# A change to a kernel

A Trainium2 kernel in raw Bass for eight cores. Each change is traced through the code before it is run; then its result is given, and at the end why.

## The kernel

This version passes the check below. Parts that the changes do not touch are left out, as marked.

~~~python
import math
import numpy as np
import ml_dtypes
import concourse.bass as bass
import concourse.mybir as mybir
from concourse.bass_utils import run_bass_kernel_spmd
F32 = mybir.dt.float32
BF16 = mybir.dt.bfloat16
I32 = mybir.dt.int32
AF = mybir.ActivationFunctionType
ALU = mybir.AluOpType
AX = mybir.AxisListType
S = 2048
DM = 2048
H = 16
NOPE = 128
RD = 64
VD = 128
QL = 768
KVL = 512
HID = 5632
NQ = 1024
NT = 16
SCALE = float(1.0 / math.sqrt(192.0))
LN_EPS = 1e-5
RMS_EPS = 1e-6
MAGIC = 8388608.0
# ... lines 28 to 36 stand in the diff
LOOK = 3
ROOT_BITS = float(0x1FBD1DF5)
C_HI = 6.28125
C_MID = float(np.float32(2 * np.pi - C_HI))
C_LO = float(np.float64(2 * np.pi) - np.float64(C_HI) - np.float64(np.float32(C_MID)))
INV2PI = float(1.0 / (2 * np.pi))
LOG1E4_32 = float(np.log(10000.0) / 32.0)
class Count:
    def __init__(self, nc, name, table):
        self.guard = nc.semaphore(name)
        self.h = self.guard.__enter__()
        self.name, self.table, self.n = name, table, 0
    def up(self, *key, by=1):
        self.n += by
        self.table[(self.name,) + key] = self.n
        return self.h, by
    def dma(self, *key):
        return self.up(*key, by=16)
    def also(self, *key):
        self.table[(self.name,) + key] = self.n
    def at(self, *key):
        return self.h, self.table.get((self.name,) + key, 1)
    def now(self):
        return self.h, self.n
class Alloc:
# ... lines 62 to 74 left out
    def ps(self, name, shape, dt=F32):
        return self.put(name, self.nc.psum_tensor("%s__%d" % (name, self.k), shape, dt))
    def free(self, *names):
        for name in sorted(names, key=lambda n: -self.order[n]):
            self.guards.pop(name).__exit__(None, None, None)
            self.order.pop(name)
class Mem:
    pass
def dram(nc):
# ... lines 84 to 86 left out
    d.x_own = inp("x_own", [NQ, DM])
    d.x_oth = inp("x_oth", [NQ, DM])
# ... lines 89 to 98 left out
    d.w_o = inp("w_o", [H * VD, DM])
    d.wg = inp("wg", [NH, 128, DM], I32)
    d.s_gate_t = inp("s_gate_t", [128, NH])
    d.wu = inp("wu", [NH, 128, DM], I32)
    d.s_up_t = inp("s_up_t", [128, NH])
    d.wd = inp("wd", [4, 11, 128, 2048], I32)
    d.s_down_b = inp("s_down_b", [128, DM])
    d.y_out = nc.dram_tensor("y", [NQ, DM], F32, kind="ExternalOutput").ap()
    d.x1_scr = nc.dram_tensor("x1_scr", [NQ, DM], F32, kind="Internal").ap()
    return d
def memory(nc):
    al, m = Alloc(nc), Mem()
    m.al = al
    sb, ps = al.sb, al.ps
    def at(name, shape, dt, kb):
        return nc.alloc_sbuf_tensor_at(name, shape, dt, offset=BASE + int(kb * 1024))
# ... lines 115 to 120 left out
    m.sgate_c = sb("sgate_c", [128, NH], F32)
    m.sup_c = sb("sup_c", [128, NH], F32)
# ... lines 123 to 133 left out
    m.bnd = sb("bnd", [16, NQ], BF16)
    m.kvn = [sb("kvn%d" % i, [128, KVL + RD], BF16) for i in range(2)]
    m.x = [at("x%d" % i, [128, DM], F32, 8 * i if i < 4 else 140 + 8 * (i - 4)) for i in range(6)]
    m.ta, m.tk, m.t1, m.t2 = [at("trig%d" % i, [128, NT, 32], F32, 32 + 2 * i) for i in range(4)]
# ... lines 138 to 142 left out
    m.wo_sb = at("wo_sb", [128, 16, DM], BF16, 0)
    m.kvT = at("kvT", [128, 4, S], BF16, 64)
    m.kpe = at("kpe", [65, S], BF16, 80)
    m.cqT = at("cqT", [128, 6, NQ], BF16, 84)
    m.cos = at("cos", [128, NT, 32], F32, 96)
    m.sin = at("sin", [128, NT, 32], F32, 98)
    m.wcq = at("wcq", [128, 16, QL], BF16, 100)
    m.wq = [at("wq%d" % i, [128, 6, 1024], BF16, 100 + 12 * i) for i in range(3)]
    m.wuv = at("wuv", [128, 4, H * VD], BF16, 124)
    m.h = [at("h%d" % i, [128, DM], BF16, 164 + 4 * i) for i in range(2)]
    m.hT = [at("hT%d" % i, [128, 16, 128], BF16, 172 + 4 * i) for i in range(2)]
    m.gkv = at("gkv", [128, KVL], F32, 198)
    m.wkvr = at("wkvr", [128, 16, KVL + RD], BF16, 180)
    m.qa = at("qa", [128, 32, 32], F32, 152)
    m.qb = at("qb", [128, 32, 32], F32, 156)
    m.qr = [at("qr%d" % i, [128, H, 2, 32], BF16, 160 + 2 * i) for i in range(2)]
    m.qrs = [at("qrs%d" % i, [128, H, RD], BF16, 164 + 2 * i) for i in range(2)]
    m.qsq = [at("qsq%d" % i, [128, 512], BF16, 96 + 2 * i) for i in range(2)]
    m.q = at("q", [128, H, NQ], BF16, 136)
    m.qpe = at("qpe", [65, H, NQ], BF16, 168)
    m.kno = [at("kno%d" % i, [128, S], BF16, 84 + 4 * i) for i in range(KRING)]
    m.p = [at("p%d" % i, [128, 512], BF16, 108 + i) for i in range(4)]
    m.rec = [at("rec%d" % i, [128, 512], F32, 112 + 2 * i) for i in range(2)]
    m.ksq = at("ksq", [128, S], BF16, 116)
    m.kpe_sq = at("kpe_sq", [64, S], BF16, 120)
# ... lines 168 to 182 stand in the diff
    m.ps_cq = ps("ps_cq", [128, 1024])
    m.ps_t = ps("ps_t", [128, 8, 128], BF16)
    al.free("ps_t", "ps_cq", "ps_v1", "ps_v0", "ps_kv", "ps_h")
    m.ps_nq = ps("ps_nq", [128, 1024])
    m.ps_q = [ps("ps_q%d" % i, [128, 512]) for i in range(2)]
    m.ps_qp = ps("ps_qp", [128, 32, 32])
    m.ps_qt = ps("ps_qt", [64, 16, 128], BF16)
    al.free("ps_qt", "ps_qp")
    m.ps_q += [ps("ps_q%d" % i, [128, 512]) for i in (2, 3)]
    m.ps_k = [ps("ps_k%d" % i, [128, 512]) for i in range(2)]
    al.free("ps_k1", "ps_k0", "ps_q3", "ps_q2", "ps_q1", "ps_q0", "ps_nq")
    m.ps_s = [ps("ps_s%d" % i, [128, 512]) for i in range(3)]
    m.ps_cx = [ps("ps_cx%d" % i, [128, 512]) for i in range(2)]
    m.ps_sm = [ps("ps_sm%d" % i, [128, 512]) for i in range(2)]
    m.ps_f = ps("ps_f", [128, 512])
    al.free("ps_f", "ps_sm1", "ps_sm0", "ps_cx1", "ps_cx0", "ps_s2", "ps_s1", "ps_s0")
# ... lines 199 to 209 stand in the diff
    def __init__(self, nc, table):
        self.every = []
        def c(name):
            self.every.append(Count(nc, name, table))
            return self.every[-1]
        self.pe, self.dve, self.act, self.pool = c("pe_done"), c("dve_done"), c("act_done"), c("pool_done")
        self.pos_in, self.gkv_in, self.small = c("pos_in"), c("gkv_in"), c("small_in")
        self.x_in = [c("x_in%d" % i) for i in range(6)]
        self.xr_in = [c("xr_in%d" % i) for i in range(2)]
        self.wkvr_in = [c("wkvr_in%d" % i) for i in range(4)]
        self.wcq_in = [c("wcq_in%d" % i) for i in range(4)]
        self.wuv_in = c("wuv_in")
        self.wq_in = [c("wq_in%d" % i) for i in range(3)]
        self.wuk_in = [c("wuk_in%d" % i) for i in range(2)]
        self.bound_in = c("bound_in")
        self.wo_in = [c("wo_in%d" % i) for i in range(16)]
        self.x1_out = [c("x1_out0"), c("x1_out1")]
        self.stg_in = [c("stg_in%d" % i) for i in range(STG)]
        self.s_down_in = c("s_down_in")
        self.x1_in = [c("x1_in%d" % i) for i in range(4)]
        self.y_out = [c("y_out%d" % i) for i in range(4)]
    def leave(self):
# ... lines 232 to 263 left out
def sync_program(e, d, m, s):
    def rows(n):
        src = d.x_oth if n < 8 else d.x_own
        e.dma_start(out=m.x[x_slot(n)][:, :], in_=src[(n % 8) * 128:(n % 8 + 1) * 128, :]).then_inc(*s.x_in[x_slot(n)].dma(n))
    rows(0)
    e.dma_start(out=m.pos[:, :], in_=d.pos).then_inc(*s.pos_in.dma("positions"))
    rows(1)
    e.dma_start(out=m.gkv[:, :], in_=d.g_kv_b).then_inc(*s.gkv_in.dma("g kv"))
    for n in range(2, NT):
        if 4 <= n < 8:
            e.wait_ge(*s.act.at("h", n - 4))
        elif n >= 10:
            e.wait_ge(*s.act.at("h", n - 2))
        rows(n)
        if n == 5:
            for out_t, in_t in ((m.second[:, :], d.second), (m.gq[:, :], d.g_q_b),
                                (m.sgate_c[:, :], d.s_gate_t), (m.sup_c[:, :], d.s_up_t)):
                e.dma_start(out=out_t, in_=in_t).then_inc(*s.small.dma("constants"))
    for h in range(H):
        e.wait_ge(*s.dve.at("bound", h))
        e.dma_start(out=m.qpe[64:65, h, :], in_=m.bnd[h:h + 1, :]).then_inc(*s.bound_in.dma(h))
    sync_second(e, d, m, s)
def gpsimd_program(e, d, m, s):
# ... lines 287 to 293 left out
    for i in range(4):
        e.dma_start(out=m.wkvr[:, 4 * i:4 * i + 4, :], in_=d.w_kvr[:, 4 * i:4 * i + 4, :]).then_inc(*s.wkvr_in[i].dma("kvr"))
    e.wait_ge(*s.pe.at("kv", 0))
    for i in range(4):
        e.dma_start(out=m.wcq[:, 4 * i:4 * i + 4, :], in_=d.w_cq[:, 4 * i:4 * i + 4, :]).then_inc(*s.wcq_in[i].dma("cq"))
    e.wait_ge(*s.pe.at("kv", 5))
    e.dma_start(out=m.wuv[:, :, :], in_=d.w_uv).then_inc(*s.wuv_in.dma("uv"))
    e.wait_ge(*s.pe.at("projected", NT - 1))
    e.dma_start(out=m.wq[0][:, :, :], in_=d.w_uq_pe).then_inc(*s.wq_in[0].dma("pe"))
    e.dma_start(out=m.wq[1][:, :, :], in_=d.w_uq_no[0, :, :, :]).then_inc(*s.wq_in[1].dma("no", 0))
    e.wait_ge(*s.pe.at("v", 63))
    e.dma_start(out=m.wq[2][:, :, :], in_=d.w_uq_no[1, :, :, :]).then_inc(*s.wq_in[2].dma("no", 1))
    qa = m.qa[:, :, :].rearrange("p (h two) f -> p h two f", two=2)
    qb = m.qb[:, :, :].rearrange("p (h two) f -> p h two f", two=2)
    for t in range(8):
        b = t % 2
        e.wait_ge(*s.dve.at("q products", t))
        if t >= 2:
            e.wait_ge(*s.pe.at("q turned", t - 2))
            e.wait_ge(*s.act.at("q pe squares", t - 2))
        e.tensor_tensor(m.qr[b][:, :, 0, :], qa[:, :, 0, :], qb[:, :, 1, :], ALU.subtract).then_inc(*pool.up("q lower", t))
        e.tensor_tensor(m.qr[b][:, :, 1, :], qa[:, :, 1, :], qb[:, :, 0, :], ALU.add).then_inc(*pool.up("q rotated", t))
    e.wait_ge(*s.pe.at("q pe", 7))
    for g in range(2):
        e.dma_start(out=m.wuk[g][:, :, :], in_=d.w_uk[g, :, :, :]).then_inc(*s.wuk_in[g].dma(g))
    def key_squares(h, n):
# ... lines 320 to 322 left out
        sl = slice(n * 512, (n + 1) * 512)
        e.tensor_tensor(m.ksq[:, sl], m.kno[h % KRING][:, sl], m.kno[h % KRING][:, sl], ALU.mult).then_inc(*pool.up("k squares", h, n))
# ... lines 325 to 327 left out
    for i in range(NU + 2):
        if i < NU and is_masked(i):
            a0 = start_of(i)
            e.wait_ge(*s.act.at("exp", i))
            e.tensor_tensor(m.p[i % 4][:, a0:a0 + 64], m.p[i % 4][:, a0:a0 + 64], m.mask[:, :], ALU.mult).then_inc(*pool.up("masked", i))
        if i >= 4 and key_step(i - 4) is not None:
            key_squares(head_of(i - 4) + LOOK, key_step(i - 4))
        if i >= 2 and (i - 2) % UNITS == 20:
            h = head_of(i - 2)
            if h:
                e.wait_ge(*s.pe.at("values", h * UNITS - 1))
                e.dma_start(out=m.wo_sb[:, h - 1, :], in_=d.w_o[(h - 1) * 128:h * 128, :]).then_inc(*s.wo_in[h - 1].dma("o"))
            if h in (3 - LOOK, 7 - LOOK):
                g = 2 if h == 3 - LOOK else 3
                e.wait_ge(*s.pe.at("k", 4 * g - 5, 3))
                e.dma_start(out=m.wuk[g % 2][:, :, :], in_=d.w_uk[g, :, :, :]).then_inc(*s.wuk_in[g % 2].dma(g))
    e.wait_ge(*s.pe.at("values", NU - 1))
    e.dma_start(out=m.wo_sb[:, H - 1, :], in_=d.w_o[(H - 1) * 128:H * 128, :]).then_inc(*s.wo_in[H - 1].dma("o"))
    gpsimd_second(e, d, m, s)
def tensor_program(t, d, m, s):
    pe = s.pe
    def turn(n):
# ... lines 350 to 355 left out
        for c in range(16):
            i = t.transpose(m.ps_h[:, c, :], m.h[n % 2][:, c * 128:(c + 1) * 128], m.iden[:, :])
            if c in (7, 15):
                i.then_inc(*pe.up("turned", n, c // 8))
# ... lines 360 to 384 left out
    def turn_kv(n):
# ... lines 386 to 389 left out
        elif n:
# ... lines 391 to 393 left out
        t.transpose(m.ps_t[0:64, 4, :], m.kvn[n % 2][:, KVL:KVL + RD], m.iden[:, :]).then_inc(*pe.up("kv turned", n))
    def turn_cq(n):
# ... lines 396 to 399 left out
        i.then_inc(*pe.up("cq turned", n))
    def values(pair, part):
# ... lines 402 to 404 left out
        kc = 2 * pair + part
# ... lines 406 to 438 left out
    def rotated_part(n):
# ... lines 440 to 446 left out
        for c in range(6):
            for half in range(2):
                i = t.matmul(qp[:, half * 512:(half + 1) * 512], m.cqT[:, c, n * 128:(n + 1) * 128],
                             m.wq[0][:, c, half * 512:(half + 1) * 512], start=(c == 0), stop=(c == 5))
        i.then_inc(*pe.up("q pe", n))
    def turn_queries(n):
# ... lines 453 to 458 left out
        i.then_inc(*pe.up("q turned", n))
    def query_head(h):
        if h % 8 == 0:
            t.wait_ge(*s.wq_in[1 + h // 8].at("no", h // 8))
        for n in range(2):
            j = 2 * h + n
            if h < 8:
                if h:
                    t.wait_ge(*(s.act if n else s.dve).at("q", j - 2))
                elif n:
                    t.wait_ge(*s.dve.at("v", 62))
            elif h < 10:
# ... lines 471 to 503 left out
    def key_norms(h, n, out):
        t.wait_ge(*s.pool.at("k squares", h, n))
        t.wait_ge(*s.act.at("k pe squares"))
        sl = slice(n * 512, (n + 1) * 512)
# ... lines 508 to 531 left out
    for i in range(NU + 2):
        if i < NU:
# ... lines 534 to 538 left out
            elif i == 2:
# ... lines 540 to 549 left out
        if n is not None:
            if n:
                t.wait_ge(*s.act.at("k", hk, n - 1))
            elif h:
# ... lines 554 to 569 left out
def vector_program(v, d, m, s):
    dve = s.dve
    def after():
        v.wait_ge(*dve.now())
# ... lines 574 to 578 left out
    after()
# ... lines 580 to 584 left out
    for n in range(NT):
        v.tensor_scalar(m.ta[:, n, :], m.invf[:, :], m.pos[:, n:n + 1], None, ALU.mult).then_inc(*dve.up("angle"))
    after()
    v.tensor_scalar(m.tk[:, :, :], m.ta[:, :, :], INV2PI, None, ALU.mult).then_inc(*dve.up("turns"))
    after()
    v.tensor_scalar(m.tk[:, :, :], m.tk[:, :, :], MAGIC, None, ALU.add).then_inc(*dve.up("turns up"))
    after()
    v.tensor_scalar(m.tk[:, :, :], m.tk[:, :, :], -MAGIC, None, ALU.add).then_inc(*dve.up("turns whole"))
    for part in (C_HI, C_MID, C_LO):
        after()
        v.tensor_scalar(m.t1[:, :, :], m.tk[:, :, :], part, None, ALU.mult).then_inc(*dve.up("part"))
        after()
        v.tensor_sub(m.ta[:, :, :], m.ta[:, :, :], m.t1[:, :, :]).then_inc(*dve.up("reduced"))
    v.wait_ge(*s.act.at("sine"))
    v.tensor_mul(m.t1[:, :, :], m.tk[:, :, :], m.tk[:, :, :]).then_inc(*dve.up("sine squared"))
    def stats(n):
# ... lines 601 to 606 left out
        after()
# ... lines 608 to 610 left out
        after()
        v.tensor_scalar(st[:, 28:29], st[:, 24:25], st[:, 27:28], -1.0, ALU.mult, ALU.mult).then_inc(*dve.up("shift", n))
    def turned_left(n):
        v.wait_ge(*s.pe.at("turned", n, 0))
# ... lines 615 to 617 left out
    def kv_rows(n):
# ... lines 619 to 621 left out
        after()
        if n >= 2:
            v.wait_ge(*s.pe.at("kv turned", n - 2))
        v.scalar_tensor_tensor(m.kvn[n % 2][:, 0:KVL], kv_bank(m, n)[:, :], rs[:, 4:5], m.gkv[:, :],
                               ALU.mult, ALU.mult).then_inc(*dve.up("kv", n))
    def rotate_key(n):
        v.wait_ge(*(s.act.at("cq dev", n) if n >= 8 else s.pe.at("projected", n)))
        kr = m.ps_cq[:, QL:QL + RD].rearrange("p (two f) -> p two f", two=2)
        v.tensor_tensor(m.ra[:, 0:2, :], kr, m.cos[:, n, :].unsqueeze(1).to_broadcast([128, 2, 32]), ALU.mult).then_inc(*dve.up("k cos", n))
        v.tensor_tensor(m.ra[:, 2:4, :], kr, m.sin[:, n, :].unsqueeze(1).to_broadcast([128, 2, 32]), ALU.mult).then_inc(*dve.up("k sin", n))
        after()
        v.tensor_sub(m.kvn[n % 2][:, KVL:KVL + 32], m.ra[:, 0, :], m.ra[:, 3, :]).then_inc(*dve.up("k lower", n))
        v.tensor_add(m.kvn[n % 2][:, KVL + 32:KVL + 64], m.ra[:, 1, :], m.ra[:, 2, :]).then_inc(*dve.up("k rotated", n))
    def cq_rows(n):
        rs = m.rs[n % 2]
        v.reciprocal(rs[:, 5:6], rs[:, 3:4]).then_inc(*dve.up("cq rdev", n))
        after()
        if n >= 10:
            v.wait_ge(*s.pe.at("cq turned", n - 2))
        v.scalar_tensor_tensor(m.cqn[n % 2][:, :], m.ps_cq[:, 0:QL], rs[:, 5:6], m.gq[:, :],
                               ALU.mult, ALU.mult).then_inc(*dve.up("cq", n))
    def cq_columns(n):
        v.wait_ge(*s.pe.at("cq turned", n))
# ... lines 645 to 654 left out
    v.tensor_mul(m.tk[:, :, :], m.tk[:, :, :], m.t2[:, :, :]).then_inc(*dve.up("half sine"))
    after()
    v.tensor_scalar(m.tk[:, :, :], m.tk[:, :, :], 2.0, None, ALU.mult).then_inc(*dve.up("sine 2"))
    v.tensor_scalar(m.t2[:, :, :], m.t1[:, :, :], -2.0, 1.0, ALU.mult, ALU.add).then_inc(*dve.up("cosine 2"))
    after()
    v.tensor_mul(m.t1[:, :, :], m.tk[:, :, :], m.t2[:, :, :]).then_inc(*dve.up("half sine 4"))
    after()
    v.tensor_mul(m.t2[:, :, :], m.tk[:, :, :], m.tk[:, :, :]).then_inc(*dve.up("sine 2 squared"))
    after()
    v.tensor_scalar(m.sin[:, :, :], m.t1[:, :, :], 2.0, None, ALU.mult).then_inc(*dve.up("sin"))
    v.tensor_scalar(m.cos[:, :, :], m.t2[:, :, :], -2.0, 1.0, ALU.mult, ALU.add).then_inc(*dve.up("cos"))
    for n in range(8):
# ... lines 667 to 672 left out
        if n == 7:
            v.wait_ge(*s.small.at("constants"))
            v.tensor_scalar(m.mask[64:128, :], m.mdif[64:128, :], 0.0, m.second[64:128, 0:1], ALU.mult, ALU.add).then_inc(*dve.up("mask"))
# ... lines 676 to 702 left out
    def query_sums(n):
        v.wait_ge(*s.act.at("q pe squares", n))
        v.reduce_sum(m.qsf[:, n % 2, :], m.qrs[n % 2][:, :, :], AX.X).then_inc(*dve.up("q pe sums of", n))
        after()
# ... lines 707 to 710 left out
    for n in range(8):
# ... lines 712 to 714 left out
        v.tensor_tensor(m.qa[:, :, :], m.ps_qp[:, :, :], m.cos[:, 8 + n, :].unsqueeze(1).to_broadcast([128, 32, 32]),
                        ALU.mult).then_inc(*dve.up("q cos", n))
        v.tensor_tensor(m.qb[:, :, :], m.ps_qp[:, :, :], m.sin[:, 8 + n, :].unsqueeze(1).to_broadcast([128, 32, 32]),
                        ALU.mult).then_inc(*dve.up("q products", n))
# ... lines 719 to 724 left out
    def key_rows(h, n, ps):
        v.wait_ge(*s.pe.at("k", h, n))
        v.tensor_copy(m.kno[h % KRING][:, n * 512:(n + 1) * 512], ps).then_inc(*dve.up("k", h, n))
    def key_max(h, n, ps):
        v.wait_ge(*s.pe.at("k norms", h, n))
        v.reduce_max(m.kmx[:, n:n + 1], ps, AX.X).then_inc(*dve.up("k max", h, n))
    def bound(h):
        k2, z, r, w = m.kmx[:, 16:17], m.kmx[:, 17:18], m.kmx[:, 18:19], m.kmx[:, 19:20]
        after()
        v.reduce_max(k2, m.kmx[:, 0:4], AX.X).then_inc(*dve.up("k max of", h))
        after()
        v.tensor_scalar(z.bitcast(I32), k2.bitcast(I32), 0.5, ROOT_BITS, ALU.mult, ALU.add).then_inc(*dve.up("root guess", h))
        after()
        v.reciprocal(r, z).then_inc(*dve.up("over guess", h))
        after()
        v.scalar_tensor_tensor(w, k2, r, z, ALU.mult, ALU.add).then_inc(*dve.up("root", h))
        after()
# ... lines 742 to 745 left out
        v.tensor_scalar(m.bnd[:, :], m.qn[:, :], w, -0.51, ALU.mult, ALU.mult).then_inc(*dve.up("bound", h))
# ... lines 747 to 756 left out
    def normalise(p):
        h, sl, b = p // 2, p % 2, p % 2
        v.wait_ge(*s.pe.at("values", h * UNITS + (UNITS - 1 if sl else 7)))
        v.reciprocal(m.rec[b][:, :], m.ps_sm[b][:, :]).then_inc(*dve.up("one over sum", p))
        after()
        v.scalar_tensor_tensor(m.q[:, h, sl * 512:(sl + 1) * 512], m.ps_cx[b][:, :], 1.0, m.rec[b][:, :],
                               ALU.mult, ALU.mult).then_inc(*dve.up("ctx", p))
# ... lines 764 to 773 left out
def kv_columns(copy, e, m, s, count, n):
    off, c0 = (64, n * 256) if n < 8 else (0, (n - 8) * 256)
    e.wait_ge(*s.pe.at("kv turned", n))
# ... lines 777 to 780 left out
def scalar_program(a, d, m, s):
    act = s.act
    def after():
        a.wait_ge(*act.now())
    a.wait_ge(*s.pool.at("iota freq"))
    a.activation(m.invf[:, :], m.invfr[:, :], AF.Exp, scale=-LOG1E4_32).then_inc(*act.up("freq"))
    a.wait_ge(*s.dve.at("reduced"))
    a.activation(m.tk[:, :, :], m.ta[:, :, :], AF.Sin, scale=0.25).then_inc(*act.up("sine"))
    def deviation(n):
        st = m.st[n % 3]
        a.wait_ge(*s.dve.at("var", n))
        a.activation(st[:, 26:27], st[:, 25:26], AF.Sqrt, bias=m.epsln[:, 0:1]).then_inc(*act.up("dev", n))
    def normalise(n):
        st = m.st[n % 3]
        a.wait_ge(*s.dve.at("shift", n))
        if n >= 2:
            a.wait_ge(*s.pe.at("turned", n - 2, 1))
        a.activation(m.h[n % 2][:, :], m.x[x_slot(n)][:, :], AF.Identity, bias=st[:, 28:29], scale=st[:, 27:28]).then_inc(*act.up("h", n))
    def turned_right(n):
        a.wait_ge(*s.pe.at("turned", n, 1))
        if n >= 2:
            a.wait_ge(*s.pe.at("projected", n - 2))
        a.activation(m.hT[n % 2][:, 8:16, :], m.ps_h[:, 8:16, :], AF.Copy).then_inc(*act.up("hT", n))
    def copy(out, in_):
        return a.activation(out, in_, AF.Copy)
    def kv_root(n):
        rs = m.rs[n % 2]
        a.wait_ge(*s.pe.at("kv", n))
        if n >= 2:
            a.wait_ge(*s.pe.at("kv turned", n - 2))
        a.activation(m.kvn[n % 2][:, 0:KVL], kv_bank(m, n)[:, :], AF.Square, accum_out=rs[:, 0:1]).then_inc(*act.up("kv squares", n))
        after()
        a.activation(rs[:, 2:3], rs[:, 0:1], AF.Sqrt, scale=1.0 / KVL, bias=m.epsrms[:, 0:1]).then_inc(*act.up("kv dev", n))
    def cq_root(n):
        rs = m.rs[n % 2]
        a.wait_ge(*s.pe.at("projected", n))
        if n >= 10:
            a.wait_ge(*s.pe.at("cq turned", n - 2))
        a.activation(m.cqn[n % 2][:, :], m.ps_cq[:, 0:QL], AF.Square, accum_out=rs[:, 1:2]).then_inc(*act.up("cq squares", n))
        after()
        a.activation(rs[:, 3:4], rs[:, 1:2], AF.Sqrt, scale=1.0 / QL, bias=m.epsrms[:, 0:1]).then_inc(*act.up("cq dev", n))
    def value_rows(n):
        kc, hg = n // 4, n % 4
        a.wait_ge(*s.pe.at("v", n))
        a.activation(m.v[:, hg * 4:(hg + 1) * 4, kc, :], m.ps_v[1][:, :].rearrange("p (h f) -> p h f", h=4), AF.Copy).then_inc(*act.up("v", n))
# ... lines 826 to 831 left out
    a.activation(m.t2[:, :, :], m.t1[:, :, :], AF.Sqrt, bias=1.0, scale=-1.0).then_inc(*act.up("trig"))
# ... lines 833 to 865 left out
    def rotated_columns(n):
        a.wait_ge(*s.pe.at("q turned", n))
        a.activation(m.qpe[0:64, :, n * 128:(n + 1) * 128], m.ps_qt[:, :, :], AF.Copy).then_inc(*act.up("q pe", n))
    def query_rows(h):
        a.wait_ge(*s.pe.at("q", 2 * h + 1))
        a.activation(m.q[:, h, 512:1024], m.ps_q[1 if h < 8 else (2 * h + 1) % 4][:, :], AF.Copy).then_inc(*act.up("q", 2 * h + 1))
        for n in (1, 0):
            if n:
                after()
# ... lines 875 to 885 left out
    rotated_squares(7)
    rotated_columns(7)
    a.wait_ge(*s.dve.at("q pe sums", 7))
    for h in range(8, H):
        query_rows(h)
    def key_rows(h, n, ps):
        a.wait_ge(*s.pe.at("k", h, n))
        a.activation(m.kno[h % KRING][:, n * 512:(n + 1) * 512], ps, AF.Copy).then_inc(*act.up("k", h, n))
    for h in range(LOOK):
        for n in (1, 3):
            key_rows(h, n, m.ps_k[1][:, :])
        if h == 0:
            a.activation(m.kpe_sq[:, :], m.kpe[0:64, :], AF.Square).then_inc(*act.up("k pe squares"))
            a.wait_ge(*s.pe.at("q norms", H - 1, 1))
            a.activation(m.qn[:, :], m.ps_nq[0:16, :], AF.Sqrt).then_inc(*act.up("q length"))
    for i in range(NU + 2):
        if i < NU:
            a0 = start_of(i)
            a.wait_ge(*s.pe.at("scores", i))
            if i >= 4:
                a.wait_ge(*s.pe.at("values", i - 4))
            a.activation(m.p[i % 4][:, a0:512], m.ps_s[i % 3][:, a0:512], AF.Exp, scale=SCALE).then_inc(*act.up("exp", i))
# ... lines 908 to 926 stand in the diff
            e.wait_ge(*s.act.at("ln2 h", tt - 2))
            e.wait_ge(*s.x1_out[b].at(tt - 2))
# ... lines 929 to 947 stand in the diff
            b = i % 4
            if i >= 4:
                e.wait_ge(*s.dve.at("y", i - 4))
                e.dma_start(out=d.y_out[((i - 4) % 8) * 128:((i - 4) % 8 + 1) * 128, (i - 4) // 8 * 512:((i - 4) // 8 + 1) * 512],
                            in_=m.y1[b][:, :]).then_inc(*s.y_out[b].dma(i - 4))
            e.dma_start(out=m.x1r[b][:, :],
                        in_=d.x1_scr[tt * 128:(tt + 1) * 128, ds * 512:(ds + 1) * 512]).then_inc(*s.x1_in[b].dma(i))
    for i in range(28, 32):
        b = i % 4
        e.wait_ge(*s.dve.at("y", i))
        e.dma_start(out=d.y_out[(i % 8) * 128:(i % 8 + 1) * 128, 1536:2048], in_=m.y1[b][:, :]).then_inc(*s.y_out[b].dma(i))
    for i in range(28, 32):
        e.wait_ge(*s.y_out[i % 4].at(i))
def o_bank(tt, ds):
    return (tt * 4 + ds + 4) % 6
def tensor_second(t, d, m, s):
    pe = s.pe
# ... lines 965 to 972 stand in the diff
                i.then_inc(*pe.up("h2 turned", tt, c // 8))
    t.wait_ge(*s.dve.at("ctx", 2 * H - 1))
    for tt in range(8):
        for ds in range(4):
            n = tt * 4 + ds
            if n >= 6:
                t.wait_ge(*s.dve.at("x1", (n - 6) // 4, (n - 6) % 4))
            for c in range(16):
                if n == 0:
                    t.wait_ge(*s.wo_in[c].at("o"))
                i = t.matmul(m.ps_o[o_bank(tt, ds)][:, :], m.q[:, c:c + 1, tt * 128:(tt + 1) * 128],
                             m.wo_sb[:, c:c + 1, ds * 512:(ds + 1) * 512], start=(c == 0), stop=(c == 15))
# ... lines 985 to 1059 stand in the diff
        for ds in range(4):
            v.wait_ge(*s.pe.at("o", tt, ds))
            if ds == 0:
                v.wait_ge(*s.xr_in[b].at("ln2", tt))
            xp = m.x1t[b][:, ds * 512:(ds + 1) * 512]
            v.tensor_add(xp, m.ps_o[o_bank(tt, ds)][:, :], xp).then_inc(*dve.up("x1", tt, ds))
            v.wait_ge(*dve.now())
            v.bn_stats(st[:, ds * 6:(ds + 1) * 6], xp).then_inc(*dve.up("x1 stats", tt, ds))
# ... lines 1068 to 1112 stand in the diff
        a.wait_ge(*s.dve.at("ln2 var", tt))
        a.activation(st[:, 26:27], st[:, 25:26], AF.Sqrt, bias=m.epsln[:, 0:1]).then_inc(*act.up("ln2 dev", tt))
        a.wait_ge(*s.dve.at("ln2 shift", tt))
        if tt >= 2:
            a.wait_ge(*s.pe.at("h2 turned", tt - 2, 1))
# ... lines 1118 to 1131 stand in the diff
    with nc.Block() as block:
        block.sync(lambda e: sync_program(e, d, m, s))
        block.tensor(lambda e: tensor_program(e, d, m, s))
        block.vector(lambda e: vector_program(e, d, m, s))
        block.scalar(lambda e: scalar_program(e, d, m, s))
        block.gpsimd(lambda e: gpsimd_program(e, d, m, s))
    s.leave()
    return nc
def build_nc():
    table = {}
    lay_out(table)
    return lay_out(table)
def up_tiles(w):
    w = np.asarray(w, dtype=np.int32).reshape(NH, 128, 16, 128)
    return np.ascontiguousarray(w.transpose(0, 3, 2, 1)).reshape(NH, 128, DM)
def down_tiles(w):
    w = np.asarray(w, dtype=np.int32).reshape(4, 512, 11, 4, 128)
    return np.ascontiguousarray(w.transpose(0, 2, 4, 3, 1)).reshape(4, 11, 128, 2048)
_cache = {}
def kernel(**inputs):
    f = lambda k: np.ascontiguousarray(np.asarray(inputs[k], dtype=np.float32))
    rows_of = lambda k, c: np.ascontiguousarray(k.reshape(c, 128, -1).transpose(1, 0, 2))
# ... lines 1154 to 1157 left out
    w = {
# ... lines 1159 to 1169 left out
        "s_down_b": wide("L0_ffn_s_down"),
        "wg": up_tiles(inputs["L0_ffn_wq_gate"]),
        "wu": up_tiles(inputs["L0_ffn_wq_up"]),
        "wd": down_tiles(inputs["L0_ffn_wq_down"]),
# ... lines 1174 to 1180 left out
    for core in range(8):
        b, half = core // 2, core % 2
        own, oth = strips[:, half, :].reshape(-1), strips[:, 1 - half, :].reshape(-1)
        sels.append((b, own))
# ... lines 1185 to 1188 left out
        m["second"] = np.full((128, 1), half, dtype=np.float32)
        in_maps.append(m)
    res = run_bass_kernel_spmd(nc, in_maps, core_ids=list(range(8)))
    y = np.empty((4, S, DM), dtype=np.float32)
    for core in range(8):
# ... lines 1194 to 1196 left out
~~~

## The check

Each version is built for the chip and then run in the instruction-level simulator with its race detector on. The run must end, and the outputs must be finite and agree with the reference within bounds. A version can fail by a data race, a semaphore race, a deadlock, NaN or inf, wrong values, a read of memory that it has not written, or a refusal by the build. The simulator fills memory that was never written with NaN and refuses most reads of bytes that still belong to an earlier tile.

## Change 1, to the kernel above

~~~diff
--- before.py
+++ after.py
@@ -28,9 +28,11 @@
 NH = HID // 128
 TOP = 229344
 BASE = TOP - 200 * 1024
-STG = 3
-RING = 6
-AHEAD = 4
+STG = 4
+RING = 12
+AHEAD = 8
+SLOTS = 11
+PIECES = 4 * NH
 UNITS = 24
 NU = H * UNITS
 KRING = 4
@@ -168,15 +170,23 @@
     m.wuk = [at("wuk%d" % i, [128, 4, 512], BF16, 100 + 4 * i) for i in range(2)]
     m.qn = at("qn", [16, NQ], F32, 132)
     m.x1t = [at("x1t%d" % i, [128, DM], F32, 64 + 8 * i) for i in range(2)]
-    m.x1r = [at("x1r%d" % i, [128, 512], F32, 64 + 2 * i) for i in range(4)]
-    m.y1 = [at("y1%d" % i, [128, 512], F32, 72 + 2 * i) for i in range(4)]
-    m.h2 = [at("h2%d" % i, [128, DM], BF16, (80, 196)[i]) for i in range(2)]
-    m.gate = [at("gate%d" % i, [128, NQ], BF16, 80 + 2 * i) for i in range(2)]
-    m.h2T = at("h2T", [128, 16, NQ], BF16, 84)
-    m.ring = [at("ring%d" % i, [128, 2048], BF16, 116 + 4 * i if i < 5 else 192) for i in range(RING)]
+    m.h2 = [at("h2%d" % i, [128, DM], BF16, 192 + 4 * i) for i in range(2)]
+    m.xc = [at("xc%d" % i, [128, 8, 512], BF16, 80 + 8 * i) for i in range(7)]
+    m.stg = [at("stg%d" % i, [128, 1024], I32, 168 + 4 * i) for i in range(STG)]
+    m.b12 = at("b12", [128, 1024], BF16, 184)
+    m.b21 = at("b21", [128, 1024], BF16, 186)
+    m.wc = [at("wc%d" % i, [128, 1024], BF16, 188 + 2 * i if i < 2 else 156 + 2 * i if i < 6 else 180 + 2 * i if i < 10 else 64)
+            for i in range(SLOTS)]
+    m.c5 = [at("c5%d" % i, [128, 512], F32, 66 + 2 * i) for i in range(2)]
+    m.c2 = at("c2", [128, 512], F32, 70)
+    m.c1 = at("c1", [128, 512], F32, 72)
+    m.c3 = at("c3", [128, 512], F32, 74)
+    m.gate = at("gate", [128, 2, NQ], BF16, 76)
     m.act = [at("act%d" % i, [128, NQ], BF16, 2 * i if i < 32 else 136 + 2 * (i - 32)) for i in range(NH)]
-    m.sdbc = at("sdbc", [128, DM], F32, 160)
-    m.stg = [at("stg%d" % i, [128, 2048], I32, 168 + 8 * i) for i in range(STG)]
+    m.ring = [at("ring%d" % i, [128, 1024], BF16, 80 + 2 * i) for i in range(RING)]
+    m.sdbc = at("sdbc", [128, DM], F32, 128)
+    m.x1r = [at("x1r%d" % i, [128, 512], F32, 104 + 2 * i) for i in range(4)]
+    m.y1 = [at("y1%d" % i, [128, 512], F32, 112 + 2 * i) for i in range(4)]
     m.ps_h = ps("ps_h", [128, 16, 128], BF16)
     m.ps_kv = ps("ps_kv", [128, 512])
     m.ps_v = [ps("ps_v%d" % i, [128, 512]) for i in range(2)]
@@ -199,11 +209,8 @@
     m.ps_o = [ps("ps_o%d" % i, [128, 512]) for i in range(6)]
     m.ps_t2 = ps("ps_t2", [128, 16, 128], BF16)
     al.free("ps_t2", *["ps_o%d" % i for i in range(6)])
-    m.ps_gate, m.ps_up = [], []
-    for i in range(2):
-        m.ps_gate.append(ps("ps_gate%d" % i, [128, 1024]))
-        m.ps_up.append(ps("ps_up%d" % i, [128, 1024]))
-    al.free("ps_gate0", "ps_gate1", "ps_up0", "ps_up1")
+    m.ps_m = [ps("ps_m%d" % i, [128, 512]) for i in range(8)]
+    al.free(*["ps_m%d" % i for i in range(8)])
     m.ps_y = [ps("ps_y%d" % i, [128, 512]) for i in range(8)]
     return m
 class Signals:
@@ -908,19 +915,31 @@
         if i >= 2 and key_step(i - 2) is not None:
             key_rows(head_of(i - 2) + LOOK, key_step(i - 2), m.ps_f[:, :])
     scalar_second(a, d, m, s)
-def ring_free(s, i):
-    return s.pe.at("used", i - RING)
+BLOCKS = ((1, 1), (0, 1), (0, 0), (1, 0))
+B22, B12, B11, B21 = range(4)
+M5, M3, M1, M2, M4, M6, M7 = range(7)
+NM = NH
+OUT = {"c12": (0, 1), "c21": (1, 0), "c22": (1, 1), "c11": (0, 0)}
+BANKS_Y = (4, 5, 6, 7, 2, 3, 0, 1)
+def piece_cast(s, n):
+    return s.act if n < PIECES else s.dve
+def slot(m, i, r):
+    return m.wc[(7 * i + r) % SLOTS]
+def product_bank(m, i, r):
+    return m.ps_m[(5 * i + {M6: M3, M7: M1}.get(r, r)) % 8]
 def sync_second(e, d, m, s):
-    def weights(i):
-        if i == 0:
+    def weights(n):
+        if n == 0:
             e.wait_ge(*s.pe.at("values", NU - 1))
-        if i >= STG:
-            e.wait_ge(*s.dve.at("cast", i - STG))
-        if i < 2 * NH:
-            src = (d.wg if i % 2 == 0 else d.wu)[i // 2, :, :]
+        if n >= STG:
+            e.wait_ge(*piece_cast(s, n - STG).at("cast", n - STG))
+        if n < PIECES:
+            i, (a, b) = n // 4, BLOCKS[n % 4]
+            src = (d.wu if i % 2 else d.wg)[i // 2 * 2 + b, :, a * 1024:(a + 1) * 1024]
         else:
-            src = d.wd[(i - 2 * NH) // 11, (i - 2 * NH) % 11, :, :]
-        e.dma_start(out=m.stg[i % STG][:, :], in_=src).then_inc(*s.stg_in[i % STG].dma(i))
+            t, half = (n - PIECES) // 2, (n - PIECES) % 2
+            src = d.wd[t // 11, t % 11, :, half * 1024:(half + 1) * 1024]
+        e.dma_start(out=m.stg[n % STG][:, :], in_=src).then_inc(*s.stg_in[n % STG].dma(n))
     for tt in range(8):
         b = tt % 2
         if tt >= 2:
@@ -929,19 +948,18 @@
         else:
             e.wait_ge(*s.pe.at("k", H - 1, 3))
         e.dma_start(out=m.x1t[b][:, :], in_=d.x_own[tt * 128:(tt + 1) * 128, :]).then_inc(*s.xr_in[b].dma("ln2", tt))
-        if tt < AHEAD:
+        if tt < STG:
             weights(tt)
-    for i in range(AHEAD, 2 * NH + 44):
-        weights(i)
+    for n in range(STG, PIECES + 88):
+        weights(n)
 def gpsimd_second(e, d, m, s):
     for tt in range(8):
         e.wait_ge(*s.dve.at("x1", tt, 3))
         e.dma_start(out=d.x1_scr[tt * 128:(tt + 1) * 128, :], in_=m.x1t[tt % 2][:, :]).then_inc(*s.x1_out[tt % 2].dma(tt))
-    e.wait_ge(*s.pe.at("o", 7, 3))
-    e.dma_start(out=m.sdbc[:, :], in_=d.s_down_b).then_inc(*s.s_down_in.dma("s_down"))
     e.wait_ge(*s.x1_out[0].at(6))
     e.wait_ge(*s.x1_out[1].at(7))
-    e.wait_ge(*s.act.at("ln2 h", 7))
+    e.wait_ge(*s.pe.at("m", NM - 1, M7))
+    e.dma_start(out=m.sdbc[:, :], in_=d.s_down_b).then_inc(*s.s_down_in.dma("s_down"))
     for ds in range(4):
         for tt in range(8):
             i = ds * 8 + tt
@@ -965,8 +983,8 @@
     def turn(tt):
         t.wait_ge(*s.act.at("ln2 h", tt))
         if tt:
-            t.wait_ge(*s.dve.at("h2T", tt - 1))
-            t.wait_ge(*s.act.at("h2T", tt - 1))
+            t.wait_ge(*s.dve.at("left read", tt - 1))
+            t.wait_ge(*s.act.at("right", tt - 1))
         for c in range(16):
             i = t.transpose(m.ps_t2[:, c, :], m.h2[tt % 2][:, c * 128:(c + 1) * 128], m.iden[:, :])
             if c in (7, 15):
@@ -985,75 +1003,157 @@
             i.then_inc(*pe.up("o", tt, ds))
         if tt:
             turn(tt - 1)
-    def gate_up(hc, which, nt):
-        g = 2 * hc + which
-        pp = (m.ps_up if which else m.ps_gate)[hc % 2]
-        for c in range(16):
-            i = t.matmul(pp[:, nt * 512:(nt + 1) * 512], m.ring[g % RING][:, c * 128:(c + 1) * 128],
-                         m.h2T[:, c:c + 1, nt * 512:(nt + 1) * 512], start=(c == 0), stop=(c == 15))
-        return i
-    t.wait_ge(*s.dve.at("h2T", 3))
-    t.wait_ge(*s.act.at("h2T", 3))
+    def product(i, r):
+        if r in (M5, M2):
+            t.wait_ge(*s.act.at("cast", 4 * i + (B22 if r == M5 else B11)))
+        else:
+            t.wait_ge(*s.dve.at("mix", i, r))
+        n = 5 * i + r - 8
+        if r == M6:
+            t.wait_ge(*s.dve.at("c12", i))
+        elif r == M7:
+            t.wait_ge(*s.dve.at("c22 part", i))
+        elif n >= 0:
+            if n % 5 == M5:
+                t.wait_ge(*s.act.at("c5", n // 5))
+            elif n % 5 == M3:
+                t.wait_ge(*s.dve.at("c22", n // 5))
+            elif n % 5 == M1:
+                t.wait_ge(*s.dve.at("c11", n // 5))
+            elif n % 5 == M2:
+                t.wait_ge(*s.act.at("c2", n // 5))
+            else:
+                t.wait_ge(*s.dve.at("c21", n // 5))
+        fresh = r not in (M6, M7)
+        for c in range(8):
+            j = t.matmul(product_bank(m, i, r)[:, :], slot(m, i, r)[:, c * 128:(c + 1) * 128], m.xc[r][:, c, :],
+                         start=(fresh and c == 0), stop=(c == 7), skip_group_check=not fresh)
+        j.then_inc(*pe.up("m", i, r))
     t.wait_ge(*s.dve.at("x1", 7, 3))
-    for which in range(2):
-        t.wait_ge(*s.dve.at("cast", which))
-        gate_up(0, which, 0)
+    t.wait_ge(*s.dve.at("tok sum", 3))
+    product(0, M5)
+    product(0, M3)
     turn(7)
-    t.wait_ge(*s.dve.at("h2T", 7))
-    t.wait_ge(*s.act.at("h2T", 7))
-    for hc in range(NH):
-        for which in range(2):
-            g = 2 * hc + which
-            if hc:
-                t.wait_ge(*s.dve.at("cast", g))
-            if hc >= 2:
-                t.wait_ge(*(s.dve.at("act", hc - 2) if which else s.act.at("silu", hc - 2)))
-            for nt in range(1 if hc == 0 else 0, 2):
-                i = gate_up(hc, which, nt)
-            i.then_inc(*pe.up("gate up", hc, which))
-            pe.also("used", g)
+    t.wait_ge(*s.dve.at("cross sum", 7))
+    product(0, M1)
+    t.wait_ge(*s.dve.at("left read", 7))
+    product(0, M2)
+    t.wait_ge(*s.act.at("right", 7))
+    product(0, M4)
+    product(0, M6)
+    t.wait_ge(*s.dve.at("cross less", 7))
+    product(0, M7)
+    for i in range(1, NM):
+        product(i, M5)
+        product(i, M3)
+        product(i, M1)
+        product(i, M2)
+        product(i, M4)
+        product(i, M6)
+        product(i, M7)
     for ds in range(4):
-        g0 = 2 * NH + ds * 11
+        g0 = PIECES + ds * 22
         def part(s0, s1, tt):
             for sec in range(s0, s1):
-                for j in range(4):
-                    hc = sec * 4 + j
-                    i = t.matmul(m.ps_y[tt][:, :], m.act[hc][:, tt * 128:(tt + 1) * 128],
-                                 m.ring[(g0 + sec) % RING][:, j * 512:(j + 1) * 512], start=(hc == 0), stop=(hc == NH - 1))
+                for j in range(2):
+                    hc = sec * 2 + j
+                    i = t.matmul(m.ps_y[BANKS_Y[tt]][:, :], m.act[hc][:, tt * 128:(tt + 1) * 128],
+                                 m.ring[(g0 - PIECES + sec) % RING][:, j * 512:(j + 1) * 512], start=(hc == 0), stop=(hc == NH - 1))
             return i
-        t.wait_ge(*s.dve.at("cast", g0))
-        t.wait_ge(*s.dve.at("cast", g0 + 1))
+        for sec in range(4):
+            t.wait_ge(*s.dve.at("cast", g0 + sec))
         for tt in range(8):
             if ds:
                 t.wait_ge(*s.dve.at("y", (ds - 1) * 8 + tt))
             elif tt == 0:
-                t.wait_ge(*s.dve.at("act", NH - 2))
+                t.wait_ge(*s.dve.at("c11", NM - 2))
+            elif tt == 3:
+                t.wait_ge(*s.act.at("c5", NM - 1))
             elif tt == 4:
-                t.wait_ge(*s.dve.at("act", NH - 1))
-            i = part(0, 2, tt)
+                t.wait_ge(*s.act.at("c2", NM - 1))
+            elif tt == 5:
+                t.wait_ge(*s.dve.at("c21", NM - 1))
+            elif tt == 6:
+                t.wait_ge(*s.dve.at("c22", NM - 1))
+            elif tt == 7:
+                t.wait_ge(*s.dve.at("c11", NM - 1))
+            i = part(0, 4, tt)
         i.then_inc(*pe.up("used", g0))
-        pe.also("used", g0 + 1)
-        for sec in range(2, 9):
+        for sec in range(1, 4):
+            pe.also("used", g0 + sec)
+        for sec in range(4, 18):
             t.wait_ge(*s.dve.at("cast", g0 + sec))
-            for j in range(4):
-                hc = sec * 4 + j
+            for j in range(2):
+                hc = sec * 2 + j
                 for tt in range(8):
-                    i = t.matmul(m.ps_y[tt][:, :], m.act[hc][:, tt * 128:(tt + 1) * 128],
-                                 m.ring[(g0 + sec) % RING][:, j * 512:(j + 1) * 512], start=False, stop=False)
+                    i = t.matmul(m.ps_y[BANKS_Y[tt]][:, :], m.act[hc][:, tt * 128:(tt + 1) * 128],
+                                 m.ring[(g0 - PIECES + sec) % RING][:, j * 512:(j + 1) * 512], start=False, stop=False)
             i.then_inc(*pe.up("used", g0 + sec))
-        t.wait_ge(*s.dve.at("cast", g0 + 9))
-        t.wait_ge(*s.dve.at("cast", g0 + 10))
+        for sec in range(18, 22):
+            t.wait_ge(*s.dve.at("cast", g0 + sec))
+        if ds == 0:
+            t.wait_ge(*s.dve.at("act", NM - 1, "c11"))
         for tt in range(8):
-            part(9, 11, tt).then_inc(*pe.up("y", ds * 8 + tt))
-        pe.also("used", g0 + 9)
-        pe.also("used", g0 + 10)
+            part(18, 22, tt).then_inc(*pe.up("y", ds * 8 + tt))
+        for sec in range(18, 22):
+            pe.also("used", g0 + sec)
 def vector_second(v, d, m, s):
     dve = s.dve
-    def cast(i):
-        v.wait_ge(*s.stg_in[i % STG].at(i))
-        if i >= RING:
-            v.wait_ge(*ring_free(s, i))
-        v.tensor_scalar(m.ring[i % RING][:, :], m.stg[i % STG][:, :], -128.0, None, ALU.add).then_inc(*dve.up("cast", i))
+    def after():
+        v.wait_ge(*dve.now())
+    def cast(n):
+        j = n - PIECES
+        v.wait_ge(*s.stg_in[n % STG].at(n))
+        if j >= RING:
+            v.wait_ge(*s.pe.at("used", n - RING))
+        else:
+            v.wait_ge(*s.pe.at("m", NM - 1, (M5, M3, M1)[j // 4]))
+        v.tensor_scalar(m.ring[j % RING][:, :], m.stg[n % STG][:, :], -128.0, None, ALU.add).then_inc(*dve.up("cast", n))
+    def left_first(tt):
+        half, cols = tt // 4, slice(tt % 4 * 128, (tt % 4 + 1) * 128)
+        turned, x11 = m.ps_t2[:, 0:8, :], m.xc[M3][:, :, cols]
+        v.wait_ge(*s.pe.at("h2 turned", tt, 0))
+        if half == 0:
+            v.tensor_copy(x11, turned).then_inc(*dve.up("left read", tt))
+        else:
+            v.tensor_sub(m.xc[M6][:, :, cols], turned, x11).then_inc(*dve.up("left less", tt))
+    def left_rest(tt):
+        half, cols = tt // 4, slice(tt % 4 * 128, (tt % 4 + 1) * 128)
+        turned = m.ps_t2[:, 0:8, :]
+        x11, x22, less = m.xc[M3][:, :, cols], m.xc[M4][:, :, cols], m.xc[M7][:, :, cols]
+        v.wait_ge(*s.act.at("right", tt))
+        if half == 0:
+            v.wait_ge(*dve.at("left read", tt))
+            v.tensor_add(m.xc[M5][:, :, cols], x11, less).then_inc(*dve.up("tok sum", tt))
+            return
+        v.tensor_add(m.xc[M1][:, :, cols], x11, x22).then_inc(*dve.up("cross sum", tt))
+        v.tensor_add(m.xc[M2][:, :, cols], turned, x22).then_inc(*dve.up("left read", tt))
+        v.tensor_sub(less, less, x22).then_inc(*dve.up("cross less", tt))
+    def blend(i, r):
+        if i >= NM:
+            return
+        b11, b22 = slot(m, i, M2), slot(m, i, M5)
+        x, y, op, casts = {M3: (m.b12, b22, ALU.subtract, (B22, B12)), M1: (b11, b22, ALU.add, (B22, B11)),
+                           M4: (m.b21, b11, ALU.subtract, (B11, B21)), M6: (b11, m.b12, ALU.add, (B12, B11)),
+                           M7: (m.b21, b22, ALU.add, (B22, B21))}[r]
+        v.wait_ge(*s.act.at("cast", 4 * i + casts[1]))
+        n = 7 * i + r - SLOTS
+        if n >= 0:
+            v.wait_ge(*s.pe.at("m", n // 7, n % 7))
+        elif r >= 2:
+            v.wait_ge(*s.pe.at("o", 7, 3))
+            if r >= 6 or i:
+                v.wait_ge(*s.pe.at("h2 turned", 7, 1))
+        v.tensor_tensor(slot(m, i, r)[:, :], x[:, :], y[:, :], op).then_inc(*dve.up("mix", i, r))
+    def gated(i, which, c):
+        if i % 2 == 0:
+            return
+        a, b = OUT[which]
+        hc = i // 2 * 2 + b
+        after()
+        v.wait_ge(*s.act.at("silu", i - 1, which))
+        v.scalar_tensor_tensor(m.act[hc][:, a * 512:(a + 1) * 512], c[:, :], m.sup_c[:, hc:hc + 1],
+                               m.gate[:, b, a * 512:(a + 1) * 512], ALU.mult, ALU.mult).then_inc(*dve.up("act", i, which))
     for tt in range(8):
         b = tt % 2
         st = m.st2[b]
@@ -1068,45 +1168,116 @@
         v.wait_ge(*dve.now())
         v.bn_aggr(st[:, 24:26], st[:, 0:24]).then_inc(*dve.up("ln2 var", tt))
         if tt:
-            h2t_left(v, m, s, tt - 1)
-        if tt < AHEAD:
-            cast(tt)
+            left_first(tt - 1)
         v.wait_ge(*s.act.at("ln2 dev", tt))
         v.reciprocal(st[:, 27:28], st[:, 26:27]).then_inc(*dve.up("ln2 rdev", tt))
         v.wait_ge(*dve.now())
         v.tensor_scalar(st[:, 28:29], st[:, 24:25], st[:, 27:28], -1.0, ALU.mult, ALU.mult).then_inc(*dve.up("ln2 shift", tt))
-    h2t_left(v, m, s, 7)
-    for hc in range(NH):
-        for g in (2 * hc + AHEAD, 2 * hc + AHEAD + 1):
-            cast(g)
-        v.wait_ge(*s.pe.at("gate up", hc, 1))
-        v.wait_ge(*s.act.at("silu", hc))
-        v.scalar_tensor_tensor(m.act[hc][:, :], m.ps_up[hc % 2][:, :], m.sup_c[:, hc:hc + 1], m.gate[hc % 2][:, :],
-                               ALU.mult, ALU.mult).then_inc(*dve.up("act", hc))
+        if tt:
+            left_rest(tt - 1)
+        if tt == 4:
+            blend(0, M3)
+    left_first(7)
+    blend(0, M1)
+    left_rest(7)
+    blend(0, M4)
+    blend(0, M6)
+    blend(0, M7)
+    for i in range(NM):
+        c5 = m.c5[i % 2]
+        v.wait_ge(*s.pe.at("m", i, M3))
+        v.wait_ge(*s.act.at("c5", i))
+        if i >= 2 and i % 2:
+            v.wait_ge(*s.act.at("silu", i - 1, "c12"))
+        v.tensor_add(m.c3[:, :], product_bank(m, i, M3)[:, :], c5[:, :]).then_inc(*dve.up("c12", i))
+        blend(i + 1, M3)
+        blend(i + 1, M1)
+        if i == NM - 1:
+            cast(PIECES)
+            cast(PIECES + 1)
+        gated(i, "c12", m.c3)
+        v.wait_ge(*s.act.at("c2", i))
+        if i % 2:
+            v.wait_ge(*s.act.at("silu", i - 1, "c22"))
+        v.tensor_sub(m.c1[:, :], product_bank(m, i, M1)[:, :], m.c2[:, :]).then_inc(*dve.up("c22 part", i))
+        blend(i + 1, M4)
+        if i == NM - 1:
+            cast(PIECES + 2)
+            cast(PIECES + 3)
+        v.wait_ge(*s.pe.at("m", i, M4))
+        v.tensor_sub(c5[:, :], product_bank(m, i, M4)[:, :], c5[:, :]).then_inc(*dve.up("c11 part", i))
+        v.tensor_add(m.c2[:, :], product_bank(m, i, M4)[:, :], m.c2[:, :]).then_inc(*dve.up("c21", i))
+        gated(i, "c21", m.c2)
+        blend(i + 1, M6)
+        if i == NM - 1:
+            cast(PIECES + 4)
+            cast(PIECES + 5)
+        v.wait_ge(*s.pe.at("m", i, M6))
+        v.tensor_add(m.c1[:, :], product_bank(m, i, M6)[:, :], m.c1[:, :]).then_inc(*dve.up("c22", i))
+        gated(i, "c22", m.c1)
+        blend(i + 1, M7)
+        v.wait_ge(*s.pe.at("m", i, M7))
+        v.tensor_add(c5[:, :], product_bank(m, i, M7)[:, :], c5[:, :]).then_inc(*dve.up("c11", i))
+        gated(i, "c11", c5)
+    cast(PIECES + 6)
+    cast(PIECES + 7)
     v.wait_ge(*s.s_down_in.at("s_down"))
     for ds in range(4):
-        for sec in range(11):
-            i = 2 * NH + ds * 11 + sec + AHEAD
-            if i < 2 * NH + 44:
-                cast(i)
+        for sec in range(22):
+            n = PIECES + ds * 22 + sec + AHEAD
+            if n < PIECES + 88:
+                cast(n)
         for tt in range(8):
             i = ds * 8 + tt
             b = i % 4
             v.wait_ge(*s.pe.at("y", i))
             if i >= 4:
                 v.wait_ge(*s.y_out[b].at(i - 4))
-            v.tensor_mul(m.y1[b][:, :], m.ps_y[tt][:, :], m.sdbc[:, ds * 512:(ds + 1) * 512]).then_inc(*dve.up("scaled", i))
+            v.tensor_mul(m.y1[b][:, :], m.ps_y[BANKS_Y[tt]][:, :], m.sdbc[:, ds * 512:(ds + 1) * 512]).then_inc(*dve.up("scaled", i))
             v.wait_ge(*s.x1_in[b].at(i))
             v.wait_ge(*dve.now())
             v.tensor_add(m.y1[b][:, :], m.y1[b][:, :], m.x1r[b][:, :]).then_inc(*dve.up("y", i))
-def h2t_left(v, m, s, tt):
-    v.wait_ge(*s.pe.at("h2 turned", tt, 0))
-    v.tensor_copy(m.h2T[:, 0:8, tt * 128:(tt + 1) * 128], m.ps_t2[:, 0:8, :]).then_inc(*s.dve.up("h2T", tt))
 def scalar_second(a, d, m, s):
     act = s.act
-    def h2t_right(tt):
+    def right(tt):
         a.wait_ge(*s.pe.at("h2 turned", tt, 1))
-        a.activation(m.h2T[:, 8:16, tt * 128:(tt + 1) * 128], m.ps_t2[:, 8:16, :], AF.Copy).then_inc(*act.up("h2T", tt))
+        out = m.xc[M7] if tt < 4 else m.xc[M4]
+        a.activation(out[:, :, tt % 4 * 128:(tt % 4 + 1) * 128], m.ps_t2[:, 8:16, :], AF.Copy).then_inc(*act.up("right", tt))
+    def cast(i, j):
+        if i >= NM:
+            return
+        n = 4 * i + j
+        a.wait_ge(*s.stg_in[n % STG].at(n))
+        if j == B12:
+            out = m.b12
+            if i:
+                a.wait_ge(*s.dve.at("mix", i - 1, M6))
+        elif j == B21:
+            out = m.b21
+            if i:
+                a.wait_ge(*s.dve.at("mix", i - 1, M7))
+        else:
+            r = M5 if j == B22 else M2
+            out = slot(m, i, r)
+            k = 7 * i + r - SLOTS
+            if k >= 0:
+                a.wait_ge(*s.pe.at("m", k // 7, k % 7))
+                if k % 7 == M2:
+                    a.wait_ge(*s.dve.at("mix", k // 7, M6))
+            elif i:
+                a.wait_ge(*s.pe.at("h2 turned", 7, 1))
+            elif r == M2:
+                a.wait_ge(*s.pe.at("o", 7, 3))
+        a.activation(out[:, :], m.stg[n % STG][:, :], AF.Copy, bias=-128.0).then_inc(*act.up("cast", n))
+    def silu(i, which, c):
+        if i % 2:
+            return
+        ta, b = OUT[which]
+        a.wait_ge(*s.dve.at(which, i))
+        if i:
+            a.wait_ge(*s.dve.at("act", i - 1, which))
+        a.activation(m.gate[:, b, ta * 512:(ta + 1) * 512], c[:, :], AF.Silu,
+                     scale=m.sgate_c[:, i + b:i + b + 1]).then_inc(*act.up("silu", i, which))
     for tt in range(8):
         b = tt % 2
         st = m.st2[b]
@@ -1118,14 +1289,33 @@
         a.activation(m.h2[b][:, :], m.x1t[b][:, :], AF.Identity, bias=st[:, 28:29],
                      scale=st[:, 27:28]).then_inc(*act.up("ln2 h", tt))
         if tt:
-            h2t_right(tt - 1)
-    h2t_right(7)
-    for hc in range(NH):
-        a.wait_ge(*s.pe.at("gate up", hc, 0))
-        if hc >= 2:
-            a.wait_ge(*s.dve.at("act", hc - 2))
-        a.activation(m.gate[hc % 2][:, :], m.ps_gate[hc % 2][:, :], AF.Silu,
-                     scale=m.sgate_c[:, hc:hc + 1]).then_inc(*act.up("silu", hc))
+            right(tt - 1)
+        if tt in (2, 3):
+            cast(0, tt - 2)
+    cast(0, B11)
+    right(7)
+    cast(0, B21)
+    for i in range(NM):
+        c5 = m.c5[i % 2]
+        a.wait_ge(*s.pe.at("m", i, M5))
+        if i >= 2 and i % 2:
+            a.wait_ge(*s.dve.at("act", i - 2, "c11"))
+        elif i < 2:
+            a.wait_ge(*s.x1_out[0].at(6))
+            a.wait_ge(*s.x1_out[1].at(7))
+        a.activation(c5[:, :], product_bank(m, i, M5)[:, :], AF.Copy).then_inc(*act.up("c5", i))
+        cast(i + 1, B22)
+        cast(i + 1, B12)
+        cast(i + 1, B11)
+        silu(i, "c12", m.c3)
+        cast(i + 1, B21)
+        a.wait_ge(*s.pe.at("m", i, M2))
+        if i and i % 2 == 0:
+            a.wait_ge(*s.dve.at("act", i - 1, "c21"))
+        a.activation(m.c2[:, :], product_bank(m, i, M2)[:, :], AF.Copy).then_inc(*act.up("c2", i))
+        silu(i, "c21", m.c2)
+        silu(i, "c22", m.c1)
+        silu(i, "c11", c5)
 def lay_out(table):
     nc = bass.Bass("TRN2", target_bir_lowering=False)
     d, m, s = dram(nc), memory(nc), Signals(nc, table)
~~~

### Trace

1. The diff, in order.
- Constants: `STG` 4, `RING` 12, `AHEAD` 8, `SLOTS` 11, `PIECES` 176.
- Memory: new `xc`, `b12`, `b21`, `wc`, `c1`, `c2`, `c3`, `c5`; moved or resized `stg`, `gate`, `h2`, `ring`, `sdbc`, `x1r`, `y1`.
- PSUM: eight `ps_m` banks replace gate/up.
- Helpers: `slot`, `product_bank`, `piece_cast`, `BANKS_Y`.
- sync: half-size weight pieces. gpsimd: waits for the last M7, then `sdbc`.
- tensor: seven products per step; down-projection sections halved.
- vector: `left_first`, `left_rest`, `blend`, combinations, `gated`.
- scalar: `right`, casts, `c5`/`c2` copies, `silu`.

2. Algebra. `left_first` puts A11 in `xc[M3]`; `right` puts A12 in `xc[M7]` and A22 in `xc[M4]`. The sums are A11+A12, A11+A22, A21+A22, A21−A11 and A12−A22. The blends are B12−B22, B11+B22, B21−B11, B11+B12 and B21+B22, so these are Strassen's seven products. M6 adds into M3's bank and M7 into M1's. Then c12 = M3+M5, c22 = (M3+M6)+(M1−M2), c21 = M4+M2 and c11 = (M1+M7)+(M4−M5). All four are right. Sums of integers in −128..127 stay within ±256, which bf16 holds exactly; only token sums round anew. The diff shows no tolerance, but the extra rounding is of bf16 size.

3. Accumulation. Can `start=(fresh and c == 0)` false for M6 lose M3? Each product fills a whole bank, and M3's eight matmuls leave its written bits set. The Trainium skill's PSUM page says a matmul without `first_mm` then adds. DVE reads M3 alone first: M6 waits `c12`, M7 waits `c22 part`. Closed.

4. Banks. i=0 uses 0..4; i=1 uses 5,6,7,0,1. `ps_o` holds 0..5 and `ps_t2` 6..7. The wait on `x1` 7,3 frees 0..5; `right` 7 and `cross less` 7 precede product(1, M3) in bank 6. Reuse distance is 8: for i=1, M2, n=0 waits `c5` 0; M4, n=1 waits `c22` 0; for i=2, M5, n=2 waits `c11` 0. Each is the last reader. At i=43 the banks are 7,0,1,2,3, and i=42 used 2..6. `BANKS_Y` takes 4 after `c11` 42, 7 after `c5` 43, 2 after `c2`, 3 after `c21`, 0 after `c22`, 1 after `c11`. Each matches.

5. SBUF bytes, in KiB. `xc` 80–136, `act[32:]` 136–160, `wc2..5` 160–168, `stg` 168–184, `b12`/`b21` 184–188, `wc0,1` 188–192, `wc6..9` 192–200 over `h2`, and 64–80 for `wc10`, `c*` and `gate` over `x1t`.
- `wc2..5` replace `m.q`: blends with r≥2 and cast(0, B11) wait `o` 7,3.
- Slot 8, from blend(1, M3), has r=1 and no direct wait. `left_rest(7)` already waited `right` 7, which follows `h2 turned` 7,1. Closed.
- `c5` waits both `x1_out` totals before writing over `x1t`; the later writers follow it.
- `ring` 80–104 covers `xc` M5, M3, M1, matching `(M5, M3, M1)[j // 4]`. `x1r` and `sdbc` wait M7; `y1` follows `y`.

6. Weight slots. blend(2, M3): n=4 waits M4 of 0. blend(1, M4): n=0 waits M5 of 0, whose last DVE reader, M7's blend, is covered because blend(1, M4) also waits cast(1, B21), which waited `mix` 0, M7. Scalar casts at r=0 displace M2's slot and also wait `mix` M6, the last reader of B11. At r=3 they displace M7's. Closed through i=43.

7. Small buffers across engines. `c3` at i=1 has no `silu` wait because of `i >= 2 and i % 2`. Is `silu(0, c12)` still reading? DVE has waited `c5` 1, which scalar issues after every silu of i=0, on a strict FIFO with cumulative completions. Closed; this covers `c1` too. `c5` odd waits `act` i−2; `c2` even waits `act` i−1.

8. Same-engine reads on DVE. `c22 part` writes `c1` and `c22` reads it; `c11 part` writes `c5` and `c11` reads it. For odd i, `gated` holds `after()`, which covers both. For even i `gated` returns first. Does another wait cover them? `m(0, M6)` follows `c12` and `mix`, not `c22 part`; `m(0, M7)` follows `c22 part`, not `c11 part`. So no semaphore covers either. Between `c22 part` and `c22` lie blend M4, `c11 part`, `c21` and blend M6; between `c11 part` and `c11` lie `c21`, blend M6, `c22` and blend M7. The Trainium skill's VectorE page warns that the drain does not protect consecutive dependent operations, and measures that one intervening DVE operation removes the staleness. Values therefore stand; a detector that demands a semaphore regardless could still object. This stays open.

9. Deadlock. DVE's tt loop issues `ln2 shift` tt before `left_rest(tt-1)`, whose `right` follows `ln2 h` tt: no cycle. Act loop i needs `mix(i, M6)` and `mix(i, M7)`, from DVE loop i−1. `c22 part` needs `c2` i, which follows `silu(i, c12)`, which needs `c12` i, issued earlier. In the down phase, ds=0 casts reach j=29, needing `used` 17, which PE gives before any `y` is needed; ds=1 reaches j=51, needing 39 = 22+17. Staging n waits cast n−4, all issued in order. Closed.

10. Operands and indices. Each DVE combination has one PSUM input. Scalar's casts are Copy with an immediate bias from I32 to bf16 in SBUF. Piece columns `a*1024` match the eight contraction chunks; `wd` halves match `hc = sec * 2 + j`. `act` 42 and 43 are read in section 21, after `act` NM−1 `c11`. Gate scale `i + b` equals `hc`.

11. Weighing. Algebra, banks, slots and waits all line up. The riskiest access is `c22` reading `c1` on even steps: it has four intervening DVE operations but no semaphore. On the skill's account it is safe, so a pass is forecast, with a data race as the main alternative.

Verdict before the run: it passes the check (chance of passing: 62 in 100).

### Result

The version failed with a data race.

~~~text
RaceCondition: Single-core race (core 0)
READ(c1_132) without proper synchronization with prior op WRITE(c1_132) which is DVE instruction #721, but this READ is only synchronized with DVE instructions through #718.
Prior Instruction I-12733 : DVE TensorTensor out=[dt.float32@c1_132_set:[[512, 128], [1, 512]]] in=[dt.float32@ps_m2__58_set:[[512, 128], [1, 512]], dt.float32@c2_131_set:[[512, 128], [1, 512]]] op=AluOpType.subtract  update:S[dve_done]++1
Current Instruction I-12744 : DVE TensorTensor out=[dt.float32@c1_132_set:[[512, 128], [1, 512]]] in=[dt.float32@ps_m1__57_set:[[512, 128], [1, 512]], dt.float32@c1_132_set:[[512, 128], [1, 512]]] op=AluOpType.add  update:S[dve_done]++1
~~~

## Why change 1 failed

Another version passed the same check. Against the failing version:

~~~diff
--- before.py
+++ after.py
@@ -1213,10 +1213,12 @@
             cast(PIECES + 4)
             cast(PIECES + 5)
         v.wait_ge(*s.pe.at("m", i, M6))
+        v.wait_ge(*dve.at("c22 part", i))
         v.tensor_add(m.c1[:, :], product_bank(m, i, M6)[:, :], m.c1[:, :]).then_inc(*dve.up("c22", i))
         gated(i, "c22", m.c1)
         blend(i + 1, M7)
         v.wait_ge(*s.pe.at("m", i, M7))
+        v.wait_ge(*dve.at("c11 part", i))
         v.tensor_add(c5[:, :], product_bank(m, i, M7)[:, :], c5[:, :]).then_inc(*dve.up("c11", i))
         gated(i, "c11", c5)
     cast(PIECES + 6)
@@ -1300,7 +1302,9 @@
         a.wait_ge(*s.pe.at("m", i, M5))
         if i >= 2 and i % 2:
             a.wait_ge(*s.dve.at("act", i - 2, "c11"))
-        elif i < 2:
+        elif i >= 2:
+            a.wait_ge(*act.at("silu", i - 2, "c11"))
+        else:
             a.wait_ge(*s.x1_out[0].at(6))
             a.wait_ge(*s.x1_out[1].at(7))
         a.activation(c5[:, :], product_bank(m, i, M5)[:, :], AF.Copy).then_inc(*act.up("c5", i))
@@ -1312,6 +1316,8 @@
         a.wait_ge(*s.pe.at("m", i, M2))
         if i and i % 2 == 0:
             a.wait_ge(*s.dve.at("act", i - 1, "c21"))
+        elif i:
+            a.wait_ge(*act.at("silu", i - 1, "c21"))
         a.activation(m.c2[:, :], product_bank(m, i, M2)[:, :], AF.Copy).then_inc(*act.up("c2", i))
         silu(i, "c21", m.c2)
         silu(i, "c22", m.c1)
~~~

The checker wants a wait or an explicit drain for a read-after-write even on one engine, here DVE. That rule comes from the message, which rejects a DVE read of `c1` that is "only synchronized with DVE instructions through #718" when the write is #721.

Banks `ps_m2` and `ps_m1` fit i=0, where `product_bank` gives 2 for M1 and 1 for M6. Counting back from the `c22 part` write at #721, `blend(1, M1)` is 720, `blend(1, M3)` 719 and the `c12` addition 718. The later read waits on `s.pe.at("m", i, M6)`, and the latest DVE count that PE had waited for is that of `c12`, which is why the coverage stops at 718. The `after()` in `gated` cannot help, because for even `i` it returns first.

The repair's `v.wait_ge(*dve.at("c22 part", i))` removes the reported pair. `v.wait_ge(*dve.at("c11 part", i))` does the same for `c5`: PE's M7 waits for `c22 part` (721), while `c11 part` is 723. That pair is likely a second report (not run). The waits are real orderings, so they cure the fault. The two Scalar waits on `silu` that the repair also adds order Scalar's own reads of `c5` and `c2` before it rewrites them; they do not touch the reported pair, and the run does not show whether the check needs them.

Four DVE operations, 722 to 725, stand between write and read. The Trainium skill's VectorE page measured that one intervening operation removes the staleness, so probably only the checker objects. The message and that measurement differ here.

The trace in hindsight. Step 8 found the exact pair but did not count it as a fault. It noted that `m(0, M6)` "follows `c12` and `mix`, not `c22 part`" and that "no semaphore covers either", which are the facts behind the message. It then used "one intervening DVE operation removes the staleness" to settle the values and left the detector's rule open, although the first is a chip measurement and the check is a race detector.

The printed code pointed to the stricter rule. `vector_program` puts `after()` between dependent operations, and `vector_second` repeats `v.wait_ge(*dve.now())` between `x1` and `bn_stats`, and before the final `y` addition. The VectorE page also says AWS's compiler treats a same-engine read-after-write as needing a semaphore.

Step 11 ranked the uncovered read as safe "on the skill's account", although step 8 had left open that a detector "could still object". Its statement that "waits all line up" is the false step, since step 8 had found two reads that no wait covers. The second pair that step 8 names, `c5` in `c11`, has its own wait in the passing version. The counts of four intervening operations are right.

To carry over. When a change splits a Vector computation into accumulations over a shared buffer, trace each in-place read to a wait that covers the Vector write itself; intervening operations do not satisfy this race detector, and a conditional helper's wait does not count on the trips where it returns early.
